# A change to a kernel

A Trainium2 kernel in raw Bass. Each change is traced through the code before it is run; then its result is given, and at the end why.

## The inputs

From the reference program:

~~~python
kernel_name = 'mk_decoder_preln_d2_seqx_r8_949e3b'
~~~

The reference program's inputs, by name, type and shape:

~~~text
x: float32 [16, 128, 256]
ctx_2048: float32 [16, 128, 256]
L0_attn_in_proj_w: float32 [1160, 256]
L0_attn_conv_w: float32 [640, 4]
L0_attn_conv_b: float32 [640]
L0_attn_dt_bias: float32 [8]
L0_attn_A_log: float32 [8]
L0_attn_D: float32 [8]
L0_attn_ssm_norm_w: float32 [512]
L0_attn_out_proj_w: float32 [256, 512]
L0_attn_norm_mamba_w: float32 [256]
L0_attn_norm_moe_w: float32 [256]
L0_attn_gate_w: float32 [8, 256]
L0_attn_w1: float32 [8, 1024, 256]
L0_attn_w2: float32 [8, 256, 1024]
L0_attn_sp1_w: float32 [128, 256]
L0_attn_sp1_b: float32 [128]
L0_attn_sp2_w: float32 [128, 128]
L0_attn_sp2_b: float32 [128]
L0_attn_harm_w: float32 [5, 128]
L0_attn_harm_b: float32 [5]
L0_attn_unc_w: float32 [1, 128]
L0_attn_unc_b: float32 [1]
L0_attn_tox_w: float32 [1, 128]
L0_attn_tox_b: float32 [1]
L0_xattn_time_decay: float32 [256]
L0_xattn_time_first: float32 [256]
L0_ffn_router_w: float32 [8, 256]
L0_ffn_w1: float32 [1024, 256]
L0_ffn_b1: float32 [1024]
L0_ffn_w2: float32 [256, 1024]
L0_ffn_b2: float32 [256]
L1_attn_Wq: float32 [256, 256]
L1_attn_Wk: float32 [256, 256]
L1_attn_Wv: float32 [256, 256]
L1_attn_Wg: float32 [256, 256]
L1_attn_Wo: float32 [256, 256]
L1_attn_gamma: float32 [256]
L1_attn_beta: float32 [256]
L1_ffn_W1: float32 [1024, 256]
L1_ffn_W2: float32 [256, 1024]
L1_ffn_W3: float32 [1024, 256]
~~~

## The kernel

This version passes the check below. Parts that the changes do not touch are left out, as marked.

~~~python
from contextlib import ExitStack
import numpy as np
import concourse.bass as bass
from concourse import mybir
F32 = mybir.dt.float32
U32 = mybir.dt.uint32
I32 = mybir.dt.int32
ALU = mybir.AluOpType
ACT = mybir.ActivationFunctionType
AX = mybir.AxisListType
P = 128
SEQS, D = 16, 256
KD = D // P
GROUP = 4
GROUPS = SEQS // GROUP
GT = GROUP * P
DI, HEADS, HD, NS = 512, 8, 64, 64
CI = DI // P
TAPS = 4
PAD = TAPS - 1
EXPERTS, FF = 8, 1024
KF = FF // P
# ... lines 23 to 31 left out
    link(v.scalar_tensor_tensor(out=halves[:, 3], in0=halves[:, 1], scalar=0.25, in1=halves[:, 1],
                                op0=ALU.mult, op1=ALU.mult))
    link(v.scalar_tensor_tensor(out=mean_var[:, :, 1], in0=halves[:, 2], scalar=1.0 / D, in1=halves[:, 3],
                                op0=ALU.mult, op1=ALU.add))
class Shared:
    pass
class Links:
    def __init__(self, eng, sem, base=0):
        self.eng, self.sem, self.base, self.n = eng, sem, base, 0
    def __call__(self, ins):
        ins.then_inc(self.sem, 1)
        self.n += 1
        self.eng.wait_ge(self.sem, self.base + self.n)
# ... lines 45 to 48 left out
def mamba_phase(nc, g):
    SS_COL = D
    VEC_STEPS = g.vec_steps_mamba
    with ExitStack() as ctx:
        def sb(name, *shape):
            return ctx.enter_context(nc.sbuf_tensor(name, list(shape), F32))
        def ps(name, *shape):
            return ctx.enter_context(nc.psum_tensor(name, list(shape), F32))
        sem = g.sem
# ... lines 58 to 98 left out
        bank_t = [ps(f"bank_t{k}", P, GT) for k in range(KD)]
# ... lines 100 to 103 left out
        loaded, consts = sem("m_loaded"), sem("m_consts")
        vec, pool_done = sem("m_vec"), sem("m_pool")
# ... lines 106 to 130 left out
        def _(sp):
            def load(dst, src):
                sp.dma_start(dst, src).then_inc(loaded, 16)
            for n in range(GROUPS):
                q = slice(GROUP * n, GROUP * n + GROUP)
                sp.dma_start(g.X[:, q, :], g.dram["x"].rearrange("b t d -> t b d")[:, q, :]).then_inc(g.x_loaded, 16)
# ... lines 137 to 152 left out
            for e in range(EXPERTS - 2):
                sp.dma_start(g.moe_w2[:, e], g.dram["moe_w2"][e]).then_inc(g.w2_loaded, 16)
# ... lines 155 to 203 left out
        def _(pe):
            pe.wait_ge(consts, 7)
            pe.wait_ge(loaded, LOADS)
            pe.wait_ge(vec, 3)
# ... lines 208 to 294 left out
        def _(act):
            act.wait_ge(loaded, LOADS)
            act.wait_ge(vec, 1)
            nc.scalar.activation(a_neg[:], a_neg[:], ACT.Exp).then_inc(g.a_exp, 1)
            with act.Fori(0, GROUPS) as i:
# ... lines 300 to 315 left out
                for n in range(2 + CI):
                    act.wait_ge(proj_ps, i * NPROJ + (n + 1))
                    dst = bcpad[:, n, :, PAD:] if n < 2 else xpad[:, n - 2, :, PAD:]
                    src = bank_p[n % 2][0:NS, :] if n < 2 else bank_p[n % 2][:]
# ... lines 320 to 350 left out
        def _(dve):
            v = nc.vector
            dve.wait_ge(loaded, LOADS)
            v.tensor_scalar(a_neg[:], a_neg[:], 80.0, None, ALU.min).then_inc(vec, 1)
            dve.wait_ge(g.a_exp, 1)
            v.tensor_scalar(a_neg[:], a_neg[:], -1.0, None, ALU.mult).then_inc(vec, 1)
            v.tensor_tensor(wout[:], wout[:], bc(ssm_w[:].unsqueeze(2), [P, CI, D]), ALU.mult).then_inc(vec, 1)
            dve.wait_ge(vec, 3)
            dve.wait_ge(consts, 7)
            with dve.Fori(0, GROUPS) as i:
# ... lines 361 to 371 left out
                for j in range(GROUP):
                    v.tensor_scalar(u_tok[:, j, :], g.X[:, i * GROUP + j, :], mean_var[:, j, 0:1],
                                    small[:, 1, j:j + 1], ALU.subtract, ALU.mult).then_inc(u_ready, 1)
# ... lines 375 to 399 left out
                def taps(n):
                    dve.wait_ge(proj_used_a, i * (2 + CI) + (n + 1))
                    if n < 2:
                        src, w, b, out = bcpad[:, n], convbc_w[:, n], convbc_b[:, n:n + 1], conv[0:NS, n % 2]
                    else:
                        src, w, b, out = xpad[:, n - 2], conv_w[:, n - 2], conv_b[:, n - 2:n - 1], conv[:, n % 2]
# ... lines 406 to 471 left out
def route_pe(nc, pe, g, r):
    pe.wait_ge(r.loaded, r.loads)
# ... lines 474 to 480 left out
    pe.wait_ge(r.logits_used, GROUPS)
# ... lines 482 to 492 left out
def route_dve(nc, dve, g, r, link, full):
# ... lines 494 to 508 left out
    v.tensor_tensor(r.work[:, 0, :], r.top[:, :, 1], r.top[:, :, 0], ALU.subtract).then_inc(r.second_less_first, 1)
# ... lines 510 to 517 left out
    def sb(name, *shape):
        return ctx.enter_context(nc.sbuf_tensor(tag + name, list(shape), F32))
    r.before = sb("before", P, P)
# ... lines 521 to 524 left out
def count_pool(nc, pool, g, r):
# ... lines 526 to 529 left out
    nc.gpsimd.tensor_tensor(r.before[:], g.upto[:], g.ident[:], ALU.subtract).then_inc(r.count_consts, 1)
# ... lines 531 to 536 left out
def count_dve(nc, dve, g, r, link):
    v = nc.vector
    dve.sem_inc(r.hot_ready, 1)
# ... lines 540 to 547 left out
    def sb(name, *shape, dt=F32):
        return ctx.enter_context(nc.sbuf_tensor(tag + name, list(shape), dt))
# ... lines 550 to 556 left out
    r.second_less_first, r.exps, r.link = g.sem(tag + "second_less_first"), g.sem(tag + "exps"), g.sem(tag + "link")
    return r
def moe_phase(nc, g):
    ROUND = float(1 << 23)
    with ExitStack() as ctx:
        def sb(name, *shape, dt=F32):
            return ctx.enter_context(nc.sbuf_tensor("e_" + name, list(shape), dt))
        def ps(name, *shape):
            return ctx.enter_context(nc.psum_tensor("e_" + name, list(shape), F32))
        sem = lambda name: g.sem("e_" + name)
        r = route_buffers(ctx, nc, g, "e_")
        w1 = sb("w1", P, EXPERTS, KD, FF)
        w2 = g.moe_w2
# ... lines 570 to 585 left out
        bank_o = ps("bank_o", P, D)
# ... lines 587 to 589 left out
        r.loaded, r.loads = sem("gate_loaded"), 16
# ... lines 591 to 606 left out
        def _(sp):
            sp.dma_start(r.gate_w[:], g.dram["gate_w"]).then_inc(r.loaded, 16)
            for e in range(EXPERTS):
                sp.dma_start(w1[:, e], g.dram["moe_w1"][e]).then_inc(w1_loaded, 16)
            sp.wait_ge(r.logits_ps, GROUPS)
            for e in range(EXPERTS - 2, EXPERTS):
                sp.dma_start(w2[:, e], g.dram["moe_w2"][e]).then_inc(g.w2_loaded, 16)
# ... lines 614 to 631 left out
        def _(pool):
            p = nc.gpsimd
            count_pool(nc, pool, g, r)
            for t in range(TILES):
                p.memset(tile_iota[:, t:t + 1], float(t)).then_inc(iota_ready, 1)
# ... lines 637 to 651 left out
        def _(pe):
# ... lines 653 to 663 left out
            def step(s, b, first, last_step):
                if not first:
                    pe.wait_ge(h_ready, s * 2)
                    for f in range(KF):
                        last = nc.tensor.transpose(bank_h[f // (KF // 2)][:, f % (KF // 2), :], h_tok[:, P * f:P * f + P],
                                                   g.ident[:])
                        if f % (KF // 2) == KF // 2 - 1:
                            last.then_inc(hT_ps, 1)
                if not last_step:
                    pe.wait_ge(x_ready, s + 1)
                    e = pe.value_load(tile_expert[0:1, bass.ds(s, 1)], min_val=0, max_val=EXPERTS - 1)
                    for n in range(2):
                        for k in range(KD):
                            last = nc.tensor.matmul(bank_u[n][:], x_feat[:, b, k, :],
                                                    w1[:, bass.ds(e, 1), k, FF // 2 * n:FF // 2 * (n + 1)]
# ... lines 679 to 681 left out
                    turn_x(s + 1, 1 - b, (s + 1) // 2 * 16 + 16 if first else (s + (1 + b) - 1) * 8 + 16)
                if not first:
                    e = pe.value_load(tile_expert[0:1, bass.ds(s - 1, 1)], min_val=0, max_val=EXPERTS - 1)
                    pe.wait_ge(hT_ready_a, s)
                    for f in range(KF):
                        if f == KF // 2:
# ... lines 688 to 690 left out
                        last = nc.tensor.matmul(bank_o[:], h_feat[:, f, :],
                                                w2[:, bass.ds(e, 1), f, :].rearrange("p a d -> p (a d)"),
                                                start=(f == 0), stop=(f == KF - 1))
# ... lines 694 to 696 left out
        def _(act):
# ... lines 698 to 704 left out
            def step(s, b, first, last_step):
                if not first:
                    act.wait_ge(hT_ps, s * 2 - 1)
                    nc.scalar.copy(h_feat[:, 0:KF // 2, :], bank_h[0][:]).then_inc(hT_ready_a, 1)
# ... lines 709 to 715 left out
        def _(dve):
            v = nc.vector
            link = Links(dve, r.link)
# ... lines 719 to 723 left out
            link(v.tensor_scalar(tiles, tiles, ROUND, None, ALU.subtract))
            link(v.memset(ones, 1.0))
            link(v.tensor_tensor_scan(end, ones, tiles, 0.0, ALU.mult, ALU.add))
            link(v.tensor_tensor(base, end, tiles, ALU.subtract))
            link(v.tensor_scalar(base, base, float(P), None, ALU.mult))
# ... lines 729 to 736 left out
            link(v.tensor_scalar(tile_iota[:], tile_iota[:], float(EXPERTS - 1), None, ALU.min))
            link(v.tensor_copy(tile_expert[:], tile_iota[:]))
            link(v.tensor_scalar(r.prob[:], r.prob[:], 0.5, None, ALU.mult))
            dve.sem_inc(table_ready, 1)
            dve.sem_inc(y_ready, 1)
            for b in range(2):
                dve.sem_inc(stored[b], 16)
            def step(s, b, first, last_step):
                if not first:
                    dve.wait_ge(hT_ps, s * 2)
                    v.tensor_copy(h_feat[:, KF // 2:, :], bank_h[1][:]).then_inc(hT_ready_v, 1)
                if not last_step:
                    for n in range(2):
                        dve.wait_ge(tanh_ready, s * 2 + (n + 1))
                        v.scalar_tensor_tensor(out=h_tok[:, FF // 2 * n:FF // 2 * (n + 1)], in0=tanh[:, n, :], scalar=1.0,
                                               in1=bank_u[n][:], op0=ALU.add, op1=ALU.mult).then_inc(h_ready, 1)
                if not first:
                    dve.wait_ge(o_ps, s)
                    dve.wait_ge(stored[1 - b], ((s - 1) // 2 * 16 + 16) if last_step else (s - 1 - (1 - b)) * 8 + 16)
                    v.tensor_copy(y_tok[:, 1 - b, :], bank_o[:]).then_inc(y_ready, 1)
# ... lines 757 to 764 left out
def wkv_phase(nc, g):
    SP1 = P + 1
    with ExitStack() as ctx:
        def sb(name, *shape):
            return ctx.enter_context(nc.sbuf_tensor(name, list(shape), F32))
        def ps(name, *shape):
            return ctx.enter_context(nc.psum_tensor(name, list(shape), F32))
        sem = g.sem
# ... lines 773 to 783 left out
        bank_t = [ps(f"k_bank_t{k}", P, GT) for k in range(KD)]
        bank_y = [ps(f"k_bank_y{j}", P, 2, D) for j in range(2)]
        bank_n = [ps(f"k_bank_n{k}", P, GT) for k in range(KD)]
        loaded, consts, vec = sem("k_loaded"), sem("k_consts"), sem("k_vec")
# ... lines 788 to 792 left out
        VEC_STEPS, PRE = 26, 5
        block = ctx.enter_context(nc.Block())
        @block.sync
        def _(sp):
            sp.dma_start(time_decay[:], g.dram["time_decay"]).then_inc(loaded, 16)
            sp.dma_start(time_first[:], g.dram["time_first"]).then_inc(loaded, 16)
            with sp.Fori(0, GROUPS // 2) as i:
                for b in range(2):
                    sp.wait_ge(v_used, i * 2 + (b + 1))
                    for k in range(KD):
                        sp.dma_start(v_feat[:, b, k], g.dram["ctx_feat"][:, k, bass.ds(i * (2 * GROUP) + b * GROUP, GROUP), :])\
                            .then_inc(v_loaded[b], 16)
        @block.gpsimd
        def _(pool):
# ... lines 807 to 810 left out
            pool.sem_inc(v_used, 2)
            pool.wait_ge(consts, 3)
            with pool.Fori(0, GROUPS // 2) as m:
                for b in range(2):
# ... lines 815 to 828 left out
                    pool.sem_inc(v_used, 1)
# ... lines 830 to 833 left out
        def _(pe):
            with pe.Fori(0, GROUPS) as i:
                for j in range(GROUP):
                    pe.wait_ge(n_ready, i * GROUP + (j + 1))
                    for k in range(KD):
                        last = nc.tensor.transpose(bank_t[k][:, P * j:P * j + P], n_tok[:, j, P * k:P * k + P], g.ident[:])
# ... lines 840 to 852 left out
        def _(act):
            act.wait_ge(loaded, 32)
            nc.scalar.activation(fac[:, 1, :], time_decay[:], ACT.Exp).then_inc(vec, 1)
            act.wait_ge(vec, 1)
            nc.scalar.activation(fac[:, 0, :], fac[:, 1, :], ACT.Exp, scale=-1.0).then_inc(vec, 1)
            act.wait_ge(vec, 4)
            nc.scalar.activation(fac[:, 3, :], fac[:, 3, :], ACT.Exp).then_inc(vec, 1)
            act.wait_ge(consts, 3)
            with act.Fori(0, GROUPS) as i:
                act.wait_ge(kT_ps, i + 1)
                for k in range(KD):
                    nc.scalar.activation(ek[:, k, :, 1:], bank_t[k][:].rearrange("p (a b) -> p a b", a=GROUP), ACT.Exp)\
                        .then_inc(ek_ready, 1)
                    nc.scalar.activation(eu[:, k, :], bank_t[k][:], ACT.Exp, bias=fac[:, 2, k:k + 1]).then_inc(ek_ready, 1)
# ... lines 867 to 870 left out
        def _(dve):
            v = nc.vector
            dve.wait_ge(loaded, 32)
            dve.wait_ge(vec, 2)
            v.tensor_scalar(fac[:, 2, :], time_first[:], 0.0, None, ALU.min).then_inc(vec, 1)
            v.tensor_scalar(fac[:, 3, :], time_first[:], 0.0, -1.0, ALU.max, ALU.mult).then_inc(vec, 1)
            dve.wait_ge(vec, 5)
# ... lines 878 to 882 left out
            def layer_norm(link, i, part, ready):
# ... lines 884 to 889 left out
                for j in range(GROUP):
                    v.tensor_scalar(n_tok[:, j, :], g.X[:, i * GROUP + j, :], mean_var[:, j, 0:1],
                                    small[:, 1, j:j + 1], ALU.subtract, ALU.mult).then_inc(ready, 1)
            with dve.Fori(0, GROUPS) as i:
                link = Links(dve, vec, i * VEC_STEPS + PRE)
                layer_norm(link, i, 0, n_ready)
                for k in range(KD):
# ... lines 897 to 905 left out
                    link(v.reciprocal(den[:, k], den[:, k]))
# ... lines 907 to 923 left out
                assert link.n == VEC_STEPS, link.n
def switch_phase(nc, g):
    UP_BANKS, OUT_BANKS = 4, 2
    with ExitStack() as ctx:
        def sb(name, *shape):
            return ctx.enter_context(nc.sbuf_tensor(name, list(shape), F32))
        def ps(name, *shape):
            return ctx.enter_context(nc.psum_tensor(name, list(shape), F32))
        sem = g.sem
        r = route_buffers(ctx, nc, g, "s_")
        w1, w2 = sb("s_w1", P, KD, FF), sb("s_w2", P, KF, D)
        b1, b2 = sb("s_b1", P, KF), sb("s_b2", 1, D)
        hid = sb("s_hid", P, 2, KF, GT)
# ... lines 937 to 944 left out
        r.loaded, r.loads = sem("s_loaded"), 16 * 5
# ... lines 946 to 948 left out
        def _(sp):
            for dst, src in ((r.gate_w, g.dram["router_w"]), (w1, g.dram["switch_w1"]), (b1, g.dram["switch_b1"]), (w2, g.dram["switch_w2"]), (b2, g.dram["switch_b2"])):
                sp.dma_start(dst[:], src).then_inc(r.loaded, 16)
# ... lines 952 to 955 left out
        def _(pe):
            route_pe(nc, pe, g, r)
            count_pe(nc, pe, g, r)
            with pe.Fori(0, GROUPS // 2) as m:
                for gb in range(2):
                    i = m * 2 + gb
                    for f in range(KF):
                        pe.wait_ge(hid_ready, i * KF + (f + 1))
                        for k in range(KD):
                            last = nc.tensor.matmul(bank_up[f % UP_BANKS][:], w1[:, k, P * f:P * f + P],
# ... lines 966 to 968 left out
                    for j in range(GROUP):
                        pe.wait_ge(added, i * GROUP + (j + 1))
                        nc.tensor.matmul(bank_out[j % OUT_BANKS][:], g.ones[0:1, :], b2[:], start=True, stop=False)
                        for f in range(KF):
                            if j == 0:
                                pe.wait_ge(hid_ready, i * KF + (f + 1 + UP_BANKS))
                            last = nc.tensor.matmul(bank_out[j % OUT_BANKS][:], hid[:, gb, f, P * j:P * j + P],
                                                    w2[:, f, :], start=False, stop=(f == KF - 1))
                        last.then_inc(out_ps, 1)
        @block.scalar
        def _(act):
            route_act(nc, act, g, r, True)
            act.sem_inc(hid_ready, UP_BANKS)
            with act.Fori(0, GROUPS // 2) as m:
                for gb in range(2):
                    for f in range(KF):
                        act.wait_ge(up_ps, m * (2 * KF) + (gb * KF + f + 1))
# ... lines 986 to 988 left out
        def _(dve):
            v = nc.vector
            link = Links(dve, r.link)
# ... lines 992 to 999 left out
            dve.sem_inc(added, OUT_BANKS)
            with dve.Fori(0, GROUPS) as i:
# ... lines 1002 to 1006 left out
def norm_buffers(ctx, nc, g, tag):
    def sb(name, *shape):
        return ctx.enter_context(nc.sbuf_tensor(tag + name, list(shape), F32))
    n = Shared()
    n.stats, n.mean_var, n.halves = sb("stats", P, GROUP, 6), sb("mean_var", P, GROUP, 2), sb("halves", P, 4, GROUP)
# ... lines 1012 to 1017 stand in the diff
        ins = v.bn_stats(n.stats[:, j, :], g.X[:, i * GROUP + j, :])
    link(ins)
    merge_stats(v, link, n.stats[:], n.mean_var, n.halves)
    v.tensor_scalar(n.small[:, 0, :], n.mean_var[:, :, 1], LN_EPS, None, ALU.add).then_inc(n.var_ready, 1)
def norm_apply_dve(nc, dve, g, n, i):
    dve.wait_ge(n.rstd_ready, i + 1)
# ... lines 1024 to 1032 stand in the diff
        .then_inc(n.rstd_ready, 1)
def turn_pe(nc, pe, g, n, banks, turned, i):
    for j in range(GROUP):
        pe.wait_ge(n.ready, i * GROUP + (j + 1))
        for k in range(KD):
            last = nc.tensor.transpose(banks[k][:, P * j:P * j + P], n.tok[:, j, P * k:P * k + P], g.ident[:])
    last.then_inc(turned, 1)
# ... lines 1040 to 1044 left out
def gla_phase(nc, g):
# ... lines 1046 to 1048 left out
    with ExitStack() as ctx:
        def sb(name, *shape):
            return ctx.enter_context(nc.sbuf_tensor("g_" + name, list(shape), F32))
        def ps(name, *shape):
            return ctx.enter_context(nc.psum_tensor("g_" + name, list(shape), F32))
        sem = lambda name: g.sem("g_" + name)
# ... lines 1055 to 1075 left out
        bank_t = [ps(f"bank_t{k}", P, GT) for k in range(2)]
# ... lines 1077 to 1079 left out
        loaded, consts, vec = sem("loaded"), sem("consts"), sem("vec")
        turned, feat_ready = sem("turned"), sem("feat_ready")
# ... lines 1082 to 1086 left out
        s_ps, att_ready, y_ps = sem("s_ps"), sem("att_ready"), sem("y_ps")
        y_var, y_rstd, y_ready, yT_ps, yT_ready, o_ps = (
            sem("y_var"), sem("y_rstd"), sem("y_ready"), sem("yT_ps"), sem("yT_ready"), sem("o_ps"))
# ... lines 1090 to 1106 stand in the diff
            p.memset(reset[:], 1.0).then_inc(consts, 1)
            p.memset(head[:], float(HK) ** -0.5).then_inc(consts, 1)
            p.memset(later[:], 0.0).then_inc(consts, 1)
# ... lines 1110 to 1115 left out
            pool.wait_ge(consts, 6)
            p.affine_select(out=head[:], in_=head[:], compare_op=ALU.is_ge, fill=0.0, base=HK - 1,
                            pattern=[[HK, GH]], channel_multiplier=-1).then_inc(consts, 1)
# ... lines 1119 to 1124 stand in the diff
                    tok = slice(P * j, P * j + P)
                    if u < KD:
                        pool.wait_ge(q_ready, i * KD + (k + 1))
                    else:
                        pool.wait_ge(s_ps, i * (2 * UNITS) + (2 * (u - 1)))
                    p.tensor_tensor(qbd[:, u % 2],
                                    bc(q_feat[:, k, tok].rearrange("p (n t) -> p n t", n=NBLK).unsqueeze(2), [P, NBLK, GH, BLK]),
                                    bc(head[:].unsqueeze(1).unsqueeze(3), [P, NBLK, GH, BLK]), ALU.mult)\
                        .then_inc(qbd_ready, 1)
                if more:
                    norm_pool(nc, pool, g, n, i + 1)
                pool.wait_ge(y_var, i + 1)
                p.tensor_tensor(y_small[:, 1, :], y_small[:, 0, :], g.neg_half[:, 0:GROUP], ALU.pow).then_inc(y_rstd, 1)
            groups(pool, first, group)
        @block.tensor
        def _(pe):
            pe.wait_ge(loaded, 16 * 7)
# ... lines 1142 to 1156 left out
            def first():
                turn_pe(nc, pe, g, n, bank_t, turned, 0)
                pe.wait_ge(feat_ready, KD)
                project("g", bank_s, g_ps)
                project("k", bank_t, k_ps)
                project("q", bank_p, q_ps)
                project_v(0)
# ... lines 1164 to 1185 left out
            def group(i, more):
                for u in range(UNITS):
                    a(i, u)
                    if u >= 2:
                        b(i, u - 2)
                if more:
                    turn_pe(nc, pe, g, n, bank_t, turned, i + 1)
                b(i, UNITS - 2)
                b(i, UNITS - 1)
                if more:
                    pe.wait_ge(feat_ready, i * KD + 2 * KD)
                    project("g", bank_s, g_ps)
                    project("k", bank_t, k_ps)
                for j in range(GROUP):
                    pe.wait_ge(y_ready, i * GROUP + (j + 1))
                    for k in range(KD):
                        last = nc.tensor.transpose(bank_p[k][:, P * j:P * j + P], y_tok[:, j, P * k:P * k + P], g.ident[:])
                last.then_inc(yT_ps, 1)
                if more:
                    project_v(i + 1)
                pe.wait_ge(yT_ready, i * KD + KD)
                if more:
                    project("q", bank_p, q_ps)
                for j in range(GROUP):
                    for k in range(KD):
                        last = nc.tensor.matmul(bank_y[j // 2][:, j % 2, :], y_feat[:, k, P * j:P * j + P], w["o"][:, k, :],
                                                start=(k == 0), stop=(k == KD - 1))
                    if j % 2:
                        last.then_inc(o_ps, 1)
            groups(pe, first, group)
        @block.scalar
        def _(act):
            s = nc.scalar
            act.wait_ge(loaded, 16 * 7)
            def feats(i):
                act.wait_ge(turned, i + 1)
                for k in range(KD):
                    s.copy(n_feat[:, k, :], bank_t[k][:]).then_inc(feat_ready, 1)
# ... lines 1224 to 1233 left out
            def spread(i):
                for x, (out, sign) in enumerate(((ek, -1.0), (eq, 1.0))):
# ... lines 1236 to 1244 left out
            def first():
                feats(0)
                gates(0)
                spread(0)
            def group(i, more):
                if more:
                    feats(i + 1)
                    gates(i + 1)
                act.wait_ge(yT_ps, i + 1)
                for k in range(KD):
                    s.activation(y_feat[:, k, :], bank_p[k][:], ACT.Identity, scale=gamma[:, k:k + 1],
                                 bias=beta[:, k:k + 1]).then_inc(yT_ready, 1)
                if more:
                    spread(i + 1)
            groups(act, first, group)
        @block.vector
        def _(dve):
            v = nc.vector
            dve.wait_ge(consts, 7)
            def gates(i, link):
                for k in range(KD):
                    dve.wait_ge(soft_ready, i * (3 * KD) + (2 * KD + k + 1))
                    v.scalar_tensor_tensor(out=logg[:, k, :], in0=bank_s[k][:], scalar=0.0, in1=soft[:, k, :],
                                           op0=ALU.min, op1=ALU.subtract).then_inc(gates_read, 1)
# ... lines 1269 to 1276 left out
                for k in range(KD):
                    v.tensor_tensor(dist[:, k, :].rearrange("p (n t) -> p n t", t=BLK),
                                    run[:, k, :].rearrange("p (n t) -> p n t", t=BLK),
                                    bc(mid[:, k].rearrange("p a n -> p (a n)").unsqueeze(2), [P, GROUP * NBLK, BLK]),
                                    ALU.subtract).then_inc(exponents, 1)
                square = [P, GROUP, NBLK, NBLK]
                for k in range(KD):
                    ins = v.tensor_tensor(hop[:, k], bc(mid[:, k].unsqueeze(3), square), bc(mid[:, k].unsqueeze(2), square),
                                          ALU.subtract)
# ... lines 1286 to 1289 left out
            def spread(i, link):
                for x, (e, banks, ps_ready, out, ready) in enumerate(((ek, bank_t, k_ps, k_feat, k_ready),
# ... lines 1292 to 1319 left out
            def first():
                link = Links(dve, vec)
                norm_stats_dve(nc, dve, g, n, link, 0)
                norm_apply_dve(nc, dve, g, n, 0)
                gates(0, link)
                spread(0, link)
                assert link.n == VEC_FIRST, link.n
            def group(i, more):
                link = Links(dve, vec, i * (VEC_FIRST + VEC_LAST) + VEC_FIRST)
                a(i, 0)
                for u in range(UNITS):
                    if u + 1 < UNITS:
                        a(i, u + 1)
                    elif more:
                        norm_apply_dve(nc, dve, g, n, i + 1)
                    if u == UNITS // 2 and more:
                        norm_stats_dve(nc, dve, g, n, link, i + 1)
                    b(i, u)
                dve.wait_ge(y_ps, i * UNITS + UNITS)
                v.memset(y_half[:, 0], 0.0)
                for j in range(GROUP):
                    ins = v.bn_stats(y_stats[:, j, :], bank_y[j // 2][:, j % 2, :])
                link(ins)
                merge_stats(v, link, y_stats[:], y_mv, y_half)
                v.tensor_scalar(y_small[:, 0, :], y_mv[:, :, 1], LN_EPS, None, ALU.add).then_inc(y_var, 1)
                dve.wait_ge(y_rstd, i + 1)
                for j in range(GROUP):
                    v.tensor_scalar(y_tok[:, j, :], bank_y[j // 2][:, j % 2, :], y_mv[:, j, 0:1], y_small[:, 1, j:j + 1],
                                    ALU.subtract, ALU.mult).then_inc(y_ready, 1)
                if more:
                    gates(i + 1, link)
                    spread(i + 1, link)
                for h in range(2):
                    dve.wait_ge(o_ps, i * 2 + (h + 1))
                    seqs = bass.ds(i * GROUP + 2 * h, 2)
                    v.tensor_tensor(g.X[:, seqs, :], g.X[:, seqs, :], bank_y[h][:], ALU.add)
                if more:
                    assert link.n == VEC_FIRST + VEC_LAST, link.n
            groups(dve, first, group)
def channel_phase(nc, g):
    SCALE = float(D) ** -0.5
    VEC_STEPS = 7 + GROUP
    with ExitStack() as ctx:
        def sb(name, *shape):
            return ctx.enter_context(nc.sbuf_tensor("c_" + name, list(shape), F32))
        def ps(name, *shape):
            return ctx.enter_context(nc.psum_tensor("c_" + name, list(shape), F32))
        sem = lambda name: g.sem("c_" + name)
        n = norm_buffers(ctx, nc, g, "c_")
        c_tok, c_feat = sb("c_tok", P, 2, GROUP, D), sb("c_feat", P, 2, KD, GROUP, P)
        peak, bias, total, inv = sb("peak", P, 2, KD), sb("bias", P, 2, KD), sb("total", P, 2, KD), sb("inv", P, 2, KD)
        prob = sb("prob", P, 2, KD, D)
# ... lines 1372 to 1378 stand in the diff
        def slots(a, b, c):
            for s in range(GROUP + 2):
# ... lines 1381 to 1384 left out
        def _(sp):
            with sp.Fori(0, GROUPS // 2) as m:
                for b in range(2):
                    sp.wait_ge(c_used, m * 2 + (b + 1))
                    seqs = bass.ds(m * (2 * GROUP) + b * GROUP, GROUP)
                    sp.dma_start(c_tok[:, b], g.dram["ctx"].rearrange("q s d -> s q d")[:, seqs, :]).then_inc(c_loaded[b], 16)
                    for k in range(KD):
# ... lines 1392 to 1401 stand in the diff
                    pe.wait_ge(c_loaded[gb], m * 48 + 48)
                    def a(j):
# ... lines 1404 to 1411 left out
                    def c(j):
                        pe.wait_ge(prob_ready, i * GROUP + (j + 1))
                        pe.wait_ge(added, i * GROUP + (j + 1))
                        for k in range(KD):
                            last = nc.tensor.matmul(bank_o[j % 2][:], c_feat[:, gb, k, j, :], prob[:, j % 2, k, :],
                                                    start=(k == 0), stop=(k == KD - 1))
                        last.then_inc(o_ps, 1)
# ... lines 1419 to 1424 stand in the diff
                    act.wait_ge(bias_ready, i * GROUP + (j + 1))
                    for k in range(KD):
                        last = nc.scalar.activation(prob[:, j % 2, k, :], bank_a[j % 2][:, k, :], ACT.Exp, scale=SCALE,
                                                    bias=bias[:, j % 2, k:k + 1], accum_out=total[:, j % 2, k:k + 1])
                    last.then_inc(exp_ready, 1)
        @block.vector
        def _(dve):
# ... lines 1432 to 1450 stand in the diff
                    dve.wait_ge(o_ps, i * GROUP + (j + 1))
                    q = i * GROUP + j
# ... lines 1453 to 1459 stand in the diff
        def sb(name, *shape):
            return ctx.enter_context(nc.sbuf_tensor("f_" + name, list(shape), F32))
        def ps(name, *shape):
# ... lines 1463 to 1471 stand in the diff
        bank_t = [ps(f"bank_t{k}", P, GT) for k in range(2)]
# ... lines 1473 to 1490 stand in the diff
                sp.dma_start(g.dram["out"].rearrange("q t d -> t q d")[:, seqs, :], g.X[:, seqs, :]).then_inc(stored, 16)
# ... lines 1492 to 1521 stand in the diff
                    for w, bank in ((w1, bank_g), (w3, bank_u)):
                        for k in range(KD):
# ... lines 1524 to 1529 stand in the diff
                        if j == 0:
                            pe.wait_ge(hid_ready, i * KF + (f + 3))
# ... lines 1532 to 1568 stand in the diff
        g.dram = dram
        g.sem = nc.alloc_semaphore
        def sb(name, *shape):
            return ctx.enter_context(nc.sbuf_tensor(name, list(shape), F32))
        g.X = sb("X", P, SEQS, D)
        g.xm_tok = sb("xm_tok_all", P, SEQS, D)
        g.moe_w2 = sb("moe_w2", P, EXPERTS, KF, D)
        g.xm_feat = g.moe_w2[:, EXPERTS - 2:].rearrange("p a b c -> p (a b c)").rearrange("p (k t) -> p k t", k=KD)
# ... lines 1577 to 1581 left out
        g.ident, g.upto, g.after, g.ones = sb("ident", P, P), sb("upto", P, P), sb("after", P, P), sb("ones", P, P)
# ... lines 1583 to 1587 left out
        before_moe = nc.snapshot_sems()
        moe_phase(nc, g)
        nc.clear_and_free_semaphores(nc.allocated_since(before_moe))
# ... lines 1591 to 1597 stand in the diff
def _tiles(a):
    return a.reshape((a.shape[0] // P, P) + a.shape[1:]).swapaxes(0, 1)
def hadamard(n):
    h = np.ones((1, 1), np.float32)
    while len(h) < n:
        h = np.block([[h, h], [h, -h]])
    return h
def laid_out(inputs):
    f = {k: np.asarray(v) for k, v in inputs.items()}
    w = lambda name: f[name]
    return {
# ... lines 1609 to 1620 left out
        "moe_w1": w("L0_attn_w1").transpose(0, 2, 1).reshape(EXPERTS, KD, P, FF).swapaxes(1, 2),
        "moe_w2": w("L0_attn_w2").transpose(0, 2, 1).reshape(EXPERTS, KF, P, D).swapaxes(1, 2),
# ... lines 1623 to 1635 left out
        "gla_gamma": _tiles(w("L1_attn_gamma")),
        "gla_beta": _tiles(w("L1_attn_beta")),
        "ctx": w("ctx_2048"),
# ... lines 1639 to 1645 stand in the diff
def kernel(**inputs):
    import concourse.bacc as bacc
# ... lines 1648 to 1658 left out
~~~

## The check

Each version is built for the chip and then run in the instruction-level simulator with its race detector on. The run must end, and the outputs must be finite and agree with the reference within bounds. A version can fail by a data race, a semaphore race, a deadlock, NaN or inf, wrong values, a read of memory that it has not written, or a refusal by the build. The simulator fills memory that was never written with NaN and refuses most reads of bytes that still belong to an earlier tile. The race detector takes semaphore waits and drains, with what follows from them, as order. Queue order serves between TensorE's matmuls and transposes, except in the row-tile case below; on another engine it does not order a compute instruction's write after an earlier compute instruction's read, whatever the distance. It also counts as data races, when nothing orders them, two engines on one PSUM bank and 32-partition quadrant, reads included; two matmuls from different row tiles of one tiling mode into one bank and quadrant; and two Pool instructions in which different Q7 cores both read or both write the same 16 partitions, the cores being counted from each operand's start partition. A wait on an engine's compute instruction covers its earlier compute instructions. Most reads of SBUF or PSUM bytes last written under another tensor's name are refused, padding included.

## Change 1, to the kernel above

~~~diff
--- before.py
+++ after.py
@@ -1012,6 +1012,11 @@
     n.small, n.tok = sb("small", P, 2, GROUP), sb("n_tok", P, GROUP, D)
     n.var_ready, n.rstd_ready, n.ready = g.sem(tag + "var_ready"), g.sem(tag + "rstd_ready"), g.sem(tag + "n_ready")
     return n
+def groups(eng, first, group):
+    first()
+    with eng.Fori(0, GROUPS - 1) as i:
+        group(i, True)
+    group(GROUPS - 1, False)
 def norm_stats_dve(nc, dve, g, n, link, i):
     v = nc.vector
     for j in range(GROUP):
@@ -1024,9 +1029,6 @@
     for j in range(GROUP):
         nc.vector.tensor_scalar(n.tok[:, j, :], g.X[:, i * GROUP + j, :], n.mean_var[:, j, 0:1], n.small[:, 1, j:j + 1],
                                 ALU.subtract, ALU.mult).then_inc(n.ready, 1)
-def norm_dve(nc, dve, g, n, link, i):
-    norm_stats_dve(nc, dve, g, n, link, i)
-    norm_apply_dve(nc, dve, g, n, i)
 def norm_pool(nc, pool, g, n, i):
     pool.wait_ge(n.var_ready, i + 1)
     nc.gpsimd.tensor_tensor(n.small[:, 1, :], n.small[:, 0, :], g.neg_half[:, 0:GROUP], ALU.pow)\
@@ -1090,17 +1092,14 @@
         block = ctx.enter_context(nc.Block())
         def scores(u, h):
             return (bank_p if u % 2 else bank_s)[h][:].rearrange("p (b h t) -> p b h t", b=NBLK // 2, h=GH)
-        def groups(eng, first, group):
-            first()
-            with eng.Fori(0, GROUPS - 1) as i:
-                group(i, True)
-            group(GROUPS - 1, False)
         @block.sync
         def _(sp):
             for m in "gkqvo":
                 sp.dma_start(w[m][:], g.dram["gla_w" + m]).then_inc(loaded, 16)
             sp.dma_start(gamma[:], g.dram["gla_gamma"]).then_inc(loaded, 16)
             sp.dma_start(beta[:], g.dram["gla_beta"]).then_inc(loaded, 16)
+            for m in ("w2", "had", "w1", "w3"):
+                sp.dma_start(g.ffn[m], g.dram["ffn_" + m]).then_inc(g.ffn_w2_loaded if m == "w2" else g.ffn_loaded, 16)
         @block.gpsimd
         def _(pool):
             p = nc.gpsimd
@@ -1119,6 +1118,17 @@
             pool.wait_ge(consts, 7)
             def first():
                 norm_pool(nc, pool, g, n, 0)
+                pool.wait_ge(g.ffn_w2_loaded, 16)
+                src, dst = g.ffn["w2"], g.ffn["w2b"]
+                for m in range(3):
+                    h = 1 << m
+                    a = src.rearrange("p (n two h) d -> p n two h d", two=2, h=h)
+                    o = dst.rearrange("p (n two h) d -> p n two h d", two=2, h=h)
+                    for x in range(KF // (2 * h)):
+                        p.tensor_tensor(o[:, x, 0], a[:, x, 0], a[:, x, 1], ALU.add).then_inc(g.folded, 1)
+                        p.tensor_tensor(o[:, x, 1], a[:, x, 0], a[:, x, 1], ALU.subtract).then_inc(g.folded, 1)
+                    pool.wait_ge(g.folded, sum(2 * (KF >> (q + 1)) for q in range(m + 1)))
+                    src, dst = dst, src
             def group(i, more):
                 for u in range(UNITS):
                     j, k = u // KD, u % KD
@@ -1372,7 +1382,7 @@
         bank_a = [ps(f"bank_a{k}", P, KD, D) for k in range(2)]
         bank_o = [ps(f"bank_o{k}", P, D) for k in range(2)]
         c_loaded, c_used = [sem("c_loaded0"), sem("c_loaded1")], sem("c_used")
-        vec = sem("vec")
+        vec, had_ps, inv_ready = sem("vec"), sem("had_ps"), sem("inv_ready")
         a_ps, bias_ready, exp_ready, prob_ready, o_ps, added = (
             sem("a_ps"), sem("bias_ready"), sem("exp_ready"), sem("prob_ready"), sem("o_ps"), sem("added"))
         block = ctx.enter_context(nc.Block())
@@ -1392,10 +1402,19 @@
                         sp.dma_start(c_feat[:, b, k], g.dram["ctx_feat"][:, k, seqs, :]).then_inc(c_loaded[b], 16)
         @block.gpsimd
         def _(pool):
-            with pool.Fori(0, GROUPS) as i:
+            norm_pool(nc, pool, g, n, 0)
+            with pool.Fori(1, GROUPS) as i:
                 norm_pool(nc, pool, g, n, i)
         @block.tensor
         def _(pe):
+            pe.wait_ge(g.ffn_loaded, 16 * 3)
+            pe.wait_ge(g.folded, 3 * KF)
+            for f in range(KF):
+                if f >= 2:
+                    pe.wait_ge(g.w2h_ready, f - 1)
+                nc.tensor.matmul(bank_o[f % 2][:], g.ffn["had"], g.ffn["w2b"][:, f, :], start=True, stop=True)\
+                    .then_inc(had_ps, 1)
+            pe.wait_ge(g.w2h_ready, KF)
             with pe.Fori(0, GROUPS // 2) as m:
                 for gb in range(2):
                     i = m * 2 + gb
@@ -1419,6 +1438,9 @@
                     slots(a, none, c)
         @block.scalar
         def _(act):
+            for f in range(KF):
+                act.wait_ge(had_ps, f + 1)
+                nc.scalar.mul(g.ffn["w2h"][:, f, :], bank_o[f % 2][:], 0.5 / float(FF) ** 0.5).then_inc(g.w2h_ready, 1)
             act.sem_inc(exp_ready, 2)
             with act.Fori(0, GROUPS) as i:
                 for j in range(GROUP):
@@ -1432,19 +1454,25 @@
             v = nc.vector
             dve.sem_inc(added, 2)
             dve.sem_inc(c_used, 2)
-            with dve.Fori(0, GROUPS) as i:
-                link = Links(dve, vec, i * VEC_STEPS)
-                norm_dve(nc, dve, g, n, link, i)
+            def first():
+                norm_stats_dve(nc, dve, g, n, Links(dve, vec), 0)
+                norm_apply_dve(nc, dve, g, n, 0)
+            def group(i, more):
+                link = Links(dve, vec, i * VEC_STEPS + 7)
                 def a(j):
                     dve.wait_ge(a_ps, i * GROUP + (j + 1))
                     if j >= 2:
                         dve.wait_ge(o_ps, i * GROUP + (j - 1))
                     link(v.tensor_reduce(peak[:, j % 2, :], bank_a[j % 2][:], AX.X, ALU.max))
                     v.tensor_scalar(bias[:, j % 2, :], peak[:, j % 2, :], -SCALE, None, ALU.mult).then_inc(bias_ready, 1)
+                    if j == 1 and more:
+                        norm_stats_dve(nc, dve, g, n, link, i + 1)
+                    if j == GROUP - 1 and more:
+                        norm_apply_dve(nc, dve, g, n, i + 1)
                 def b(j):
                     dve.wait_ge(exp_ready, i * GROUP + (j + 3))
-                    v.reciprocal(inv[:, j % 2, :], total[:, j % 2, :]).then_inc(g.c_inv, 1)
-                    dve.wait_ge(g.c_inv, i * GROUP + (j + 1))
+                    v.reciprocal(inv[:, j % 2, :], total[:, j % 2, :]).then_inc(inv_ready, 1)
+                    dve.wait_ge(inv_ready, i * GROUP + (j + 1))
                     v.tensor_tensor(prob[:, j % 2], prob[:, j % 2], bc(inv[:, j % 2, :].unsqueeze(2), [P, KD, D]), ALU.mult)\
                         .then_inc(prob_ready, 1)
                 def c(j):
@@ -1453,7 +1481,9 @@
                     v.tensor_tensor(g.X[:, q, :], g.X[:, q, :], bank_o[j % 2][:], ALU.add).then_inc(added, 1)
                 slots(a, b, c)
                 dve.sem_inc(c_used, 1)
-                assert link.n == VEC_STEPS, link.n
+                if more:
+                    assert link.n == VEC_STEPS, link.n
+            groups(dve, first, group)
 def ffn_phase(nc, g):
     VEC_STEPS = 7 + KF
     with ExitStack() as ctx:
@@ -1463,9 +1493,7 @@
             return ctx.enter_context(nc.psum_tensor("f_" + name, list(shape), F32))
         sem = lambda name: g.sem("f_" + name)
         n = norm_buffers(ctx, nc, g, "f_")
-        w1, w3 = sb("w1", P, KD, FF), sb("w3", P, KD, FF)
-        w2, w2b, w2h = sb("w2", P, KF, D), sb("w2b", P, KF, D), sb("w2h", P, KF, D)
-        had = sb("had", P, P)
+        w1, w3, w2h = g.ffn["w1"], g.ffn["w3"], g.ffn["w2h"]
         n_feat = sb("n_feat", P, KD, GT)
         tanh, silu = sb("tanh", P, 2, GT), sb("silu", P, 2, GT)
         hid = sb("hid", P, KF, GT)
@@ -1473,18 +1501,13 @@
         bank_g = [ps(f"bank_g{k}", P, GT) for k in range(2)]
         bank_u = [ps(f"bank_u{k}", P, GT) for k in range(2)]
         bank_o = [ps(f"bank_o{k}", P, D) for k in range(2)]
-        loaded, w_loaded, vec = sem("loaded"), sem("w_loaded"), sem("vec")
-        fold, had_ps, had_used = sem("fold"), sem("had_ps"), sem("had_used")
+        vec = sem("vec")
         turned, feat_ready, gu_ps, tanh_ready, hid_ready = (
             sem("turned"), sem("feat_ready"), sem("gu_ps"), sem("tanh_ready"), sem("hid_ready"))
         o_ps, added, stored = sem("o_ps"), sem("added"), sem("stored")
         block = ctx.enter_context(nc.Block())
         @block.sync
         def _(sp):
-            sp.dma_start(w2[:], g.dram["ffn_w2"]).then_inc(loaded, 16)
-            sp.dma_start(had[:], g.dram["hadamard"]).then_inc(loaded, 16)
-            sp.dma_start(w1[:], g.dram["ffn_w1"]).then_inc(w_loaded, 16)
-            sp.dma_start(w3[:], g.dram["ffn_w3"]).then_inc(w_loaded, 16)
             with sp.Fori(0, GROUPS) as i:
                 sp.wait_ge(added, i * GROUP + (GROUP + 2))
                 seqs = bass.ds(i * GROUP, GROUP)
@@ -1492,30 +1515,14 @@
             sp.wait_ge(stored, 16 * GROUPS)
         @block.gpsimd
         def _(pool):
-            pool.wait_ge(loaded, 32)
-            src, dst = w2, w2b
-            for m in range(3):
-                h = 1 << m
-                a = src[:].rearrange("p (n two h) d -> p n two h d", two=2, h=h)
-                o = dst[:].rearrange("p (n two h) d -> p n two h d", two=2, h=h)
-                for x in range(KF // (2 * h)):
-                    nc.gpsimd.tensor_tensor(o[:, x, 0], a[:, x, 0], a[:, x, 1], ALU.add).then_inc(fold, 1)
-                    nc.gpsimd.tensor_tensor(o[:, x, 1], a[:, x, 0], a[:, x, 1], ALU.subtract).then_inc(fold, 1)
-                pool.wait_ge(fold, sum(2 * (KF >> (q + 1)) for q in range(m + 1)))
-                src, dst = dst, src
-            pool.sem_inc(g.folded, 1)
-            with pool.Fori(0, GROUPS) as i:
+            norm_pool(nc, pool, g, n, 0)
+            with pool.Fori(1, GROUPS) as i:
                 norm_pool(nc, pool, g, n, i)
         @block.tensor
         def _(pe):
-            pe.wait_ge(g.folded, 1)
-            for f in range(KF):
-                if f >= 2:
-                    pe.wait_ge(had_used, f - 1)
-                nc.tensor.matmul(bank_o[f % 2][:], had[:], w2b[:, f, :], start=True, stop=True).then_inc(had_ps, 1)
-            pe.wait_ge(w_loaded, 32)
-            with pe.Fori(0, GROUPS) as i:
-                turn_pe(nc, pe, g, n, bank_t, turned, i)
+            def first():
+                turn_pe(nc, pe, g, n, bank_t, turned, 0)
+            def group(i, more):
                 pe.wait_ge(feat_ready, i * KD + KD)
                 for f in range(KF):
                     pe.wait_ge(hid_ready, i * KF + (f + 1))
@@ -1524,6 +1531,8 @@
                             last = nc.tensor.matmul(bank[f % 2][:], w[:, k, P * f:P * f + P], n_feat[:, k, :],
                                                     start=(k == 0), stop=(k == KD - 1))
                     last.then_inc(gu_ps, 1)
+                if more:
+                    turn_pe(nc, pe, g, n, bank_t, turned, i + 1)
                 for j in range(GROUP):
                     pe.wait_ge(added, i * GROUP + (j + 1))
                     for f in range(KF):
@@ -1532,37 +1541,46 @@
                         last = nc.tensor.matmul(bank_o[j % 2][:], hid[:, f, P * j:P * j + P], w2h[:, f, :],
                                                 start=(f == 0), stop=(f == KF - 1))
                     last.then_inc(o_ps, 1)
+            groups(pe, first, group)
         @block.scalar
         def _(act):
-            for f in range(KF):
-                act.wait_ge(had_ps, f + 1)
-                nc.scalar.mul(w2h[:, f, :], bank_o[f % 2][:], 0.5 / float(FF) ** 0.5).then_inc(had_used, 1)
-            with act.Fori(0, GROUPS) as i:
+            def feats(i):
                 act.wait_ge(turned, i + 1)
                 for k in range(KD):
                     nc.scalar.copy(n_feat[:, k, :], bank_t[k][:]).then_inc(feat_ready, 1)
+            def group(i, more):
                 for f in range(KF):
                     act.wait_ge(gu_ps, i * KF + (f + 1))
                     nc.scalar.activation(tanh[:, f % 2, :], bank_g[f % 2][:], ACT.Tanh, scale=0.5).then_inc(tanh_ready, 1)
+                if more:
+                    feats(i + 1)
+            groups(act, lambda: feats(0), group)
         @block.vector
         def _(dve):
             v = nc.vector
-            dve.wait_ge(had_used, KF)
             dve.sem_inc(hid_ready, 2)
             dve.sem_inc(added, 2)
-            with dve.Fori(0, GROUPS) as i:
-                link = Links(dve, vec, i * VEC_STEPS)
-                norm_dve(nc, dve, g, n, link, i)
+            def first():
+                norm_stats_dve(nc, dve, g, n, Links(dve, vec), 0)
+                norm_apply_dve(nc, dve, g, n, 0)
+            def group(i, more):
+                link = Links(dve, vec, i * VEC_STEPS + 7)
                 for f in range(KF):
                     dve.wait_ge(tanh_ready, i * KF + (f + 1))
                     link(v.scalar_tensor_tensor(out=silu[:, f % 2, :], in0=tanh[:, f % 2, :], scalar=1.0,
                                                 in1=bank_g[f % 2][:], op0=ALU.add, op1=ALU.mult))
                     v.tensor_tensor(hid[:, f, :], silu[:, f % 2, :], bank_u[f % 2][:], ALU.mult).then_inc(hid_ready, 1)
+                    if f == 1 and more:
+                        norm_stats_dve(nc, dve, g, n, link, i + 1)
+                    if f == 4 and more:
+                        norm_apply_dve(nc, dve, g, n, i + 1)
                 for j in range(GROUP):
                     dve.wait_ge(o_ps, i * GROUP + (j + 1))
                     q = i * GROUP + j
                     v.tensor_tensor(g.X[:, q, :], g.X[:, q, :], bank_o[j % 2][:], ALU.add).then_inc(added, 1)
-                assert link.n == VEC_STEPS, link.n
+                if more:
+                    assert link.n == VEC_STEPS, link.n
+            groups(dve, first, group)
 def build_program(nc, dram):
     with ExitStack() as ctx:
         g = Shared()
@@ -1591,7 +1609,12 @@
         nc.all_engine_barrier()
         wkv_phase(nc, g)
         switch_phase(nc, g)
-        g.c_inv, g.folded = g.sem("c_inv"), g.sem("f_folded")
+        g.ffn = {m: g.moe_w2[:, n] for n, m in enumerate(("w2", "w2b", "w2h"))}
+        g.ffn.update({m: g.moe_w2[:, n].rearrange("p a b -> p (a b)").rearrange("p (k f) -> p k f", k=KD)
+                      for n, m in ((3, "w1"), (4, "w3"))})
+        g.ffn["had"] = g.moe_w2[:, 5, 0, 0:P]
+        g.ffn_w2_loaded, g.ffn_loaded = g.sem("ffn_w2_loaded"), g.sem("ffn_loaded")
+        g.folded, g.w2h_ready = g.sem("folded"), g.sem("w2h_ready")
         gla_phase(nc, g)
         channel_phase(nc, g)
         ffn_phase(nc, g)
@@ -1639,7 +1662,7 @@
         "ffn_w1": _tiles(w("L1_ffn_W1").T),
         "ffn_w3": _tiles(w("L1_ffn_W3").T),
         "ffn_w2": _tiles(w("L1_ffn_W2").T),
-        "hadamard": hadamard(P),
+        "ffn_had": hadamard(P),
         "A_log": w("L0_attn_A_log"),
         "D": w("L0_attn_D").reshape(CI, 2).T,
     }
~~~

### Trace

1. The diff, hunk by hunk.
 - `groups` moves to module level: `first()`, a loop over 3 groups, then a static last group.
 - `norm_dve` is removed.
 - gla sync: four more DMAs into `g.ffn` w2, had, w1 and w3, on `g.ffn_w2_loaded` and `g.ffn_loaded`.
 - gla Pool `first`: a three-stage add/subtract fold between w2 and w2b, incrementing `g.folded`.
 - channel semaphores: `had_ps` and `inv_ready` are added; the latter replaces `g.c_inv`.
 - channel Pool: group 0 of `norm_pool` is peeled.
 - channel PE: four wait lines and eight Hadamard matmuls into `bank_o`. Channel ACT: eight scaled copies into w2h.
 - channel DVE: the norm of group i+1 is placed inside group i.
 - ffn: weight buffers, loads, fold and Hadamard are removed; PE, ACT and DVE use `groups`.
 - `build_program`: `g.ffn` views of `g.moe_w2` slots 0 to 5, and four semaphores.
 - the dram key `hadamard` becomes `ffn_had`.

2. Views. `g.moe_w2` is [128, 8, 8, 256]; one slot is 2048 floats. w2, w2b and w2h are [128, 8, 256]. w1 and w3 are rearranged to [128, 2, 1024], also 2048 floats. had is slot 5, row 0, columns 0 to 127, which is [128, 128]. Slots 0 to 5 do not touch `g.xm_feat`, which starts at `EXPERTS - 2` = 6. All views keep the tensor name `moe_w2`, so no other name last wrote the bytes. The dram name `"ffn_" + m` gives ffn_had, matched by the last hunk.

3. Do the new loads overwrite expert weights still being read? The readers are the expert matmuls in `moe_phase`. `nc.all_engine_barrier()` and two whole phases stand between them and `gla_phase`. The slots have no other printed user in those phases, so this closes.

4. Load counts. w2 alone feeds `g.ffn_w2_loaded`, and Pool waits for 16, the full increment of one DMA. had, w1 and w3 feed `g.ffn_loaded`, and PE waits for `16 * 3` = 48, the full total of three. The Trainium skill's DMA page says that only full counts mean landed data; both waits ask for the full count. Pool operands are SBUF, fp32 and start at partition 0, so the GpSimd prohibition on PSUM is not touched.

5. The fold, run by hand with KF = 8.
 - m = 0, h = 1: `for x in range(KF // (2 * h))` gives 4 trips. Each issues one ADD and one SUBTRACT, each with `.then_inc(g.folded, 1)`. Count 8. The wait is `2 * (8 >> 1)` = 8. Met.
 - m = 1, h = 2: 2 trips, 4 increments, count 12. The wait is 8 + 4 = 12. Met. The source is w2b and the destination is w2; the wait for 8 ordered the reads of w2 before these writes.
 - m = 2, h = 4: 1 trip, 2 increments, count 14. The wait is 8 + 4 + 2 = 14. Met. The destination is w2b again, so the final result lies in w2b, which PE reads.
 The instructions become larger as h grows, hence fewer: `o[:, x, 0]` is [128, h, 256]. The fold sits in `first`, and `groups` calls `first()` once, outside the loop. The final value of `g.folded` is 14.

6. Who waits on `g.folded`? Pool, as above, and channel PE: `pe.wait_ge(g.folded, 3 * KF)`. That is 24. Is there another increment that could bring 14 to 24? The diff removes the earlier `pool.sem_inc(g.folded, 1)` from ffn, and the only `.then_inc(g.folded, 1)` lines printed are the two in the fold. The semaphore is created just before `gla_phase`, so no earlier phase can have raised it. In the version before, the one increment of this semaphore came from ffn Pool and PE waited for 1. An omitted line that adds 10 is not indicated by anything, and the changed text is all printed. Therefore the wait needs 24 and at most 14 arrive.

7. Does the wait really block the kernel? It stands first in the channel PE program, before any Hadamard matmul. `had_ps` then stays 0, and ACT stops at `act.wait_ge(had_ps, f + 1)` with f = 0. PE issues no attention matmul either, so `a_ps` stays 0 and DVE stops at `dve.wait_ge(a_ps, i * GROUP + (j + 1))` in `a(0)`, after it has finished the norm of group 0. Nothing can free PE, since Pool's remaining work in that phase is `norm_pool`, which does not touch `g.folded`. The run cannot end.

8. Can anything fail before the channel phase is reached? In gla, Pool does the fold between `norm_pool(..., 0)` and group 0. Besides its own stage counts, met in step 5, it waits only on the w2 load, which sync issues after seven unconditional loads, so gla's Pool proceeds. The ADD and SUBTRACT of one trip write disjoint halves and read the same bytes, all from partition 0, so each Q7 core stays in its own 16 partitions. Stage to stage, the waits of step 5 supply the order that the race detector asks for between Pool instructions that touch the same bytes. No race there.

9. Channel DVE before the stall. `first` makes 7 links from base 0, and group i starts from `i * VEC_STEPS + 7` with VEC_STEPS = 11. Group 0 would make 4 peak links and 7 statistics links, 11 in all, matching the assert under `if more`. Rewriting n_tok at j = 3 follows the wait on `a_ps` for the last sequence of the group. The placement is sound, though only group 0's norm would run before the stall.

10. The remaining places, which are past the stall. `inv_ready` counts one per `b`, with a wait for i * 4 + j + 1, as `g.c_inv` did. Hadamard bank reuse: f >= 2 waits `g.w2h_ready` for f - 1, so bank f % 2 has been copied out by ACT. `pe.wait_ge(g.w2h_ready, KF)` then orders all eight copies before `c` writes `bank_o`.

11. ffn, also past the stall. `turn_pe(i + 1)` follows group i's up matmuls and writes `bank_t` only after `feat_ready` showed ACT done with it. ACT's `feats(i + 1)` rewrites n_feat after `turned`, which follows those matmuls. The DVE count is 8 silu links plus 7, equal to `7 + KF` = 15. w1, w3 and w2h are ordered by the channel PE waits. No second fault shows.

12. Weighing. The one fault is arithmetic and holds on every schedule: the fold halves its instruction count at each stage, 8 + 4 + 2 = 14, while PE waits for three full stages of 8. The phases before it show no failing access. The forecast is a kernel that gets through gla and then stops at the start of the channel phase, with PE, ACT and DVE waiting for ever.

Verdict before the run: it deadlocks (chance of passing: 2 in 100).

### Result

The version deadlocked.

~~~text
DeadlockException: Deadlock detected!
simulate(): machine quiescent with 47 timeline(s) still parked — deadlock:
  core 0 I-4508: parked on SemWait { wait: SyncWait { sync_type: semaphore, id: 214, ant_name: Some("c_var_ready"), wait_mode: sem_ge_reg, wait_value: None, wait_reg: Some("Pool_tmp_4505") }, receive_overhead_ns: 35 }
  core 0 I-4515: parked on SemWait { wait: SyncWait { sync_type: semaphore, id: 182, ant_name: Some("folded"), wait_mode: sem_ge_imm, wait_value: Some(24), wait_reg: None }, receive_overhead_ns: 29 }
  core 0 I-4634: parked on SemWait { wait: SyncWait { sync_type: semaphore, id: 221, ant_name: Some("c_had_ps"), wait_mode: sem_ge_imm, wait_value: Some(1), wait_reg: None }, receive_overhead_ns: 8 }
[cut]
~~~

## Trying a fix

Step 6 found it: the second printed line, parked on `folded` with `wait_value: Some(24)`, is PE's `pe.wait_ge(g.folded, 3 * KF)`, against 14 increments. `c_had_ps` at 1 is ACT behind it. The message is cut. PE's wait must ask for 14, the fold's own total.

~~~diff
--- before.py
+++ after.py
@@ -1409,5 +1409,5 @@
         def _(pe):
             pe.wait_ge(g.ffn_loaded, 16 * 3)
-            pe.wait_ge(g.folded, 3 * KF)
+            pe.wait_ge(g.folded, 2 * (KF - 1))
             for f in range(KF):
                 if f >= 2:
~~~

With KF = 8 the new count is 14, which Pool's three stages of 8, 4 and 2 increments supply in full, so PE sees the finished `w2b` and starts the Hadamard matmuls. No buffer or semaphore is added. The risk is a fault in the channel or ffn phase that the stall hid; the printed bank reuse, link totals of 11 and 15, and the early norms all come out right when recounted. Chance of passing: 90 in 100.

The patched version passed the check.

The pass confirms that 14 can be reached and that the run ends with values in bounds; it was not run on a chip. The patch cures the fault: PE still waits for the whole fold, and nothing of the change is given up. The totals 11 and 15 in the forecast rest on 7 links partly in left-out lines, but their asserts held when both versions were built. No other printed wait shows the slip.

## Why change 1 failed

A wait above the sum of every increment that can reach its semaphore never returns; the rule comes from the code and the message. Before the change Pool waited out the stages on its own `fold` counter and then raised `g.folded` once, so PE's wait for 1 did not depend on the number of instructions. A chip would hang too: the Trainium skill's page on hangs names unsatisfiable semaphore waits as a cause.

The trace in hindsight. Steps 5 and 6 decided it, and the run of the patched version bears them out. Step 7 is wrong in one detail: the wait on `g.folded` is the second line of the channel PE program, after `pe.wait_ge(g.ffn_loaded, 16 * 3)`, which its three loads meet. Its chain still matches the message for PE and ACT. The Pool wait on "c_var_ready" fits as well: it is likely the peeled loop waiting for group 1's variance, which DVE produces only inside group 0. Step 9 rests on the partly left-out body of `merge_stats` for its 7 links, and on the left-out order in `slots`; the constant `7 + GROUP` = 11 supports the count. The patched version, which changes only the wait value, settles for the simulator that the aliased `g.ffn` views, the loads and the reordered norms of steps 2 to 4 and 8 to 11 are accepted together. No second fault showed.

To carry over. Where a wait counts increments that a loop nest makes, sum the actual trips stage by stage, since stages may shrink, and compare the total with the wait value.
